# A change to a kernel

A Trainium2 kernel in raw Bass. Each change is traced through the code before it is run; then its result is given, and at the end why.

## The inputs

From the reference program:

~~~python
kernel_name = 'mk_adaln_attn_ffn_d1_seqx_r4_1d57a6'
~~~

The reference program's inputs, by name, type and shape:

~~~text
x: float32 [32, 64, 1024]
cond_128: float32 [32, 128]
fside_S_0: float32 [64]
L0_cond_W0: float32 [128, 128]
L0_cond_b0: float32 [128]
L0_cond_W1: float32 [128, 128]
L0_cond_b1: float32 [128]
L0_cond_W2: float32 [128, 8]
L0_cond_b2: float32 [8]
L0_cond_weight: float32 [8, 64, 64, 1]
L0_cond_bias_k: float32 [8, 64]
L0_attn_Wqkv: float32 [1024, 1088]
L0_attn_Wo: float32 [1024, 1024]
L0_cond2_weight: float32 [64, 16, 9]
L0_cond2_c_weight: float32 [64, 128]
L0_ffn_weight: float32 [1024, 1024]
L0_ffn_lora_A: float32 [8, 1024, 16]
L0_ffn_lora_B: float32 [8, 16, 1024]
L0_ffn_gw1: float32 [32, 1024]
L0_ffn_gb1: float32 [32]
L0_ffn_ln_gamma: float32 [32]
L0_ffn_ln_beta: float32 [32]
L0_ffn_gw2: float32 [8, 32]
L0_ffn_gb2: float32 [8]
~~~

## The kernel

This version passes the check below. Parts that the changes do not touch are left out, as marked.

~~~python
from contextlib import ExitStack
import numpy as np
import concourse.bass as bass
from concourse import mybir
F32 = mybir.dt.float32
F32R = mybir.dt.float32r
ALU = mybir.AluOpType
ACT = mybir.ActivationFunctionType
AX = mybir.AxisListType
P = 128
BS, CH, L = 32, 64, 1024
PAIRS = BS // 2
KC = L // P
NH, HD = 32, 32
QKV = NH * HD + 2 * HD
EX = 8
R = 16
GH = 4 * EX
LG = EX * R + GH
TAPS, PH = 9, 8
LP = L // PH
GROUPS = 4
GC = CH // GROUPS
Y_CUT = 416
N_TOK = BS * CH
CAPACITY = int(3.0 * N_TOK / EX)
XC = PH * (LP + 1)
HALF = 1024
NEG = -1e30
COND1 = BS + 2 * (P + 1)
COND2 = 2 * EX + 4 * CH
COND_ATT = 4
COND_ROWS = 8
COND_AGG = 5
GP = 4
GATE_PARTS = (7, 15, 27, 32)
def wait_past(eng, semaphore, value):
    if not isinstance(value, int) or value > 0:
        eng.wait_ge(semaphore, value)
def build(nc, xt, xp, cond1_d, cond2_d, c_w, wq, wkv, wo, tab, ident_d,
          conv_w, ffn_w, lg_w, lora_b, gate_c, out):
    agg_d = nc.dram_tensor("agg_d", (BS, CH, CH), F32, kind="Internal").ap()
    aggb_d = nc.dram_tensor("aggb_d", (PAIRS, P), F32, kind="Internal").ap()
    ctxb_d = nc.dram_tensor("ctxb_d", (PAIRS, P), F32, kind="Internal").ap()
    x1_d = nc.dram_tensor("x1_d", (PAIRS, P, XC), F32, kind="Internal").ap()
    ctx = ExitStack()
    with ctx:
        def sb(name, shape, dt=F32, stack=ctx):
            return stack.enter_context(nc.sbuf_tensor(name, shape, dt))
        def sem(name):
            return ctx.enter_context(nc.semaphore(name))
        weights = ExitStack()
        wq_hi = sb("wq_hi", [P, KC, QKV], F32R, weights)
# ... lines 54 to 61 left out
        ident = sb("ident", [P, P])
# ... lines 63 to 101 left out
        wsum = sb("wsum", [P, QKV], F32, early)
# ... lines 103 to 113 left out
        spare2 = sb("spare2", [P, 2, L], F32, early)
        early.close()
        at_hi = sb("at_hi", [P, KC, P], F32R, a_mem)
# ... lines 117 to 124 left out
        lgw = sb("lgw", [P, KC, LG])
# ... lines 126 to 142 left out
        cnt = sb("cnt", [P, 2, EX])
        allow = sb("allow", [P, 2, EX])
        wmix = sb("wmix", [P, PAIRS, EX])
        ones_c = sb("ones_c", [P, P])
# ... lines 147 to 150 left out
        places = [stage[:], x8a[:].rearrange(rows3)[:, 0:L], sc[:, 0:16, :].rearrange(rows3), sc[:, 16:32, :].rearrange(rows3),
                  pt[:, 0:8, :].rearrange(rows3), pt[:, 8:16, :].rearrange(rows3), xres[:].rearrange(rows3)[:, 0:L],
                  xt_sb[:].rearrange(rows3), y[:], spare[:],
                  spare2[:, 0, :], spare2[:, 1, :]]
        PLACE = [0, 1, 2, 3, 4, 5, 0, 1] + [6, 0, 1, 10, 11, 6, 0, 1] + [0, 7, 9, 8, 0, 7, 9, 8]
        def before_in_place(n):
            return max((m for m in range(n) if PLACE[m] == PLACE[n]), default=None)
        def landed(eng, n):
            eng.wait_ge(ld_stage[PLACE[n]], 16 * (PLACE[:n + 1].count(PLACE[n])))
        slot = [ctx.enter_context(nc.psum_tensor(f"slot{i}", [P, HALF], F32)) for i in range(3)]
        bank6 = ctx.enter_context(nc.psum_tensor("bank6", [P, 512], F32))
        bank7 = ctx.enter_context(nc.psum_tensor("bank7", [P, 512], F32))
        ld_cond1, ld_cond2, ld_const, ld_late = sem("ld_cond1"), sem("ld_cond2"), sem("ld_const"), sem("ld_late")
# ... lines 164 to 167 left out
        zeroed, cond_pe, cond_act, cond_dve = sem("zeroed"), sem("cond_pe"), sem("cond_act"), sem("cond_dve")
        agg_copied = sem("agg_copied")
        w_hi_done, w_lo_done, w_sum_done = sem("w_hi_done"), sem("w_lo_done"), sem("w_sum_done")
        wsum_kv, cs_psum, cs_ready = sem("wsum_kv"), sem("cs_psum"), sem("cs_ready")
        wkv_hi_done, wkv_lo_done, kv_ready = sem("wkv_hi_done"), sem("wkv_lo_done"), sem("kv_ready")
        x_hi_ready, x_lo_ready, y_psum, y_ready = sem("x_hi_ready"), sem("x_lo_ready"), sem("y_psum"), sem("y_ready")
        qt_psum, k_ready, qt_ready, vv_psum = sem("qt_psum"), sem("k_ready"), sem("qt_ready"), sem("vv_psum")
# ... lines 175 to 178 left out
        at_psum, at_hi_ready, at_lo_ready = sem("at_psum"), sem("at_hi_ready"), sem("at_lo_ready")
        wo_psum, x1_ready = sem("wo_psum"), sem("x1_ready")
        ld_lgw, ld_lb, ld_gc, st_out = sem("ld_lgw"), sem("ld_lb"), sem("ld_gc"), sem("st_out")
        ld_x8, ld_ctx, ld_x1r = ([sem(f"{n}{u}") for u in range(2)] for n in ("ld_x8", "ld_ctx", "ld_x1r"))
        conv_psum, cv_ready, cv_kept = sem("conv_psum"), sem("cv_ready"), sem("cv_kept")
        lg_psum, lg_ready = sem("lg_psum"), sem("lg_ready")
        gate_dve, gate_act, cnt_hot, cnt_psum, wmix_ready = sem("gate_dve"), sem("gate_act"), sem("cnt_hot"), sem("cnt_psum"), sem("wmix_ready")
# ... lines 186 to 189 left out
        LAST = PAIRS - 1
        flat = "p a b -> p (a b)"
        def in_blocks(t, h):
            return t[:, 4 * h:4 * h + 4, 1 - h:1 - h + LP]
        def product(s, h):
            return slot[s][:, 512 * h:512 * h + 512].rearrange("p (q k) -> p q k", q=PH // 2)
        block = ctx.enter_context(nc.Block())
        @block.sync
        def _(sp):
            sp.dma_start(cond1[:], cond1_d).then_inc(ld_cond1, 16)
            sp.dma_start(cond2[:], cond2_d).then_inc(ld_cond2, 16)
            sp.dma_start(xt_sb[:], xt[0]).then_inc(ld_xt, 16)
            sp.dma_start(wkv_sb[:], wkv).then_inc(ld_wkv, 16)
            sp.dma_start(ident[:], ident_d).then_inc(ld_const, 16)
            def stage_in(n, src):
                m = before_in_place(n)
                if m is not None:
                    sp.wait_ge(w_hi_done, m + 1)
                    sp.wait_ge(w_lo_done, m + 1)
                    if m < KC:
                        sp.wait_ge(w_sum_done, m + 1)
                sp.dma_start(places[PLACE[n]], src).then_inc(ld_stage[PLACE[n]], 16)
            for c in range(KC):
                stage_in(c, wq[c])
                if c == 1:
                    sp.dma_start(cw_sb[:], c_w).then_inc(ld_const, 16)
            sp.wait_ge(agg_copied, 1)
            for g in range(4):
                sp.dma_start(agg_d[:, GC * g:GC * g + GC, :].rearrange("b i o -> b (i o)"),
                             agg_sb[BS * g:BS * g + BS, :]).then_inc(st_rows, 16)
            sp.wait_ge(cond_dve, COND_ROWS)
            sp.dma_start(aggb_d.rearrange("n (b o) -> (n b) o", b=2), rows[:, 0, :]).then_inc(st_rows, 16)
            sp.dma_start(ctxb_d.rearrange("n (b o) -> (n b) o", b=2), rows[:, 1, :]).then_inc(st_rows, 16)
            sp.wait_ge(st_rows, 96)
            sp.wait_ge(zeroed, 4)
            def load_agg(n):
                for b in range(2):
                    for r in range(2):
                        sp.dma_start(bdagg[CH * b:CH * b + CH, b, r, :], agg_d[2 * n + b]).then_inc(ld_agg, 16)
                sp.dma_start(aggb[:], aggb_d[n].partition_broadcast(P)).then_inc(ld_aggb, 16)
            load_agg(0)
# ... lines 231 to 233 left out
            def next_x(n):
                sp.wait_ge(y_psum, n)
                sp.dma_start(xt_sb[:], xt[n]).then_inc(ld_xt, 16)
            def next_agg(n):
                sp.wait_ge(vv_psum, n)
                sp.wait_ge(qt_ready, n)
                load_agg(n)
            def residual(n):
                wait_past(sp, st_x1, 16 * n)
                sp.dma_start(xres[:].rearrange(flat), xp[n]).then_inc(ld_xres, 16)
            def store_x1(n):
                sp.wait_ge(x1_ready, n + 1)
                sp.dma_start(x1_d[n], xres[:].rearrange(flat)).then_inc(st_x1, 16)
            next_x(1)
            sp.wait_ge(cs_psum, 1)
# ... lines 249 to 255 left out
            sp.wait_ge(w_hi_done, 2 * KC)
            sp.wait_ge(w_lo_done, 2 * KC)
            residual(0)
            next_x(3)
            store_x1(0)
            def a_loads(i):
                next_agg(i + 1)
                residual(i - 1)
                next_x(i + 2)
                store_x1(i - 1)
# ... lines 266 to 268 left out
            residual(LAST - 2)
            for c in range(4):
                if c == 1:
                    sp.wait_ge(y_psum, PAIRS)
                if c == 3:
                    sp.wait_ge(qt_psum, PAIRS)
                stage_in(2 * KC + c, ffn_w[c])
            store_x1(LAST - 2)
            residual(LAST - 1)
            def load_conv(n, u):
                sp.dma_start((x8a, x8b)[u][:], x1_d[n].rearrange("(g c) (q k) -> (c q) g k", c=GC, q=PH)
                             ).then_inc(ld_x8[u], 16)
                sp.dma_start(ctxb[:, u, :], ctxb_d[n].partition_broadcast(P)).then_inc(ld_ctx[u], 16)
            for c in range(4, KC):
                stage_in(2 * KC + c, ffn_w[c])
            sp.dma_start(wc[:], conv_w).then_inc(ld_late, 16)
            sp.wait_ge(score_ready, 2 * PAIRS)
            load_conv(0, 0)
            load_conv(1, 1)
            store_x1(LAST - 1)
            residual(LAST)
            sp.dma_start(lgw[:], lg_w).then_inc(ld_lgw, 16)
            sp.wait_ge(w_hi_done, 2 * KC + 5)
            sp.wait_ge(w_lo_done, 2 * KC + 5)
            sp.dma_start(stage[:], lora_b).then_inc(ld_lb, 16)
            sp.wait_ge(conv_psum, 1)
            sp.wait_ge(cv_ready, 1)
            load_conv(2, 0)
            sp.wait_ge(conv_psum, 2)
            sp.wait_ge(cv_ready, 2)
            load_conv(3, 1)
            store_x1(LAST)
            sp.dma_start(gc[:], gate_c).then_inc(ld_gc, 16)
# ... lines 302 to 307 left out
            def load_x1r(n, u):
                sp.dma_start(x1r[:, u, :, :].rearrange(flat), x1_d[n]).then_inc(ld_x1r[u], 16)
            def store(n, u):
                sp.wait_ge(out_ready, n + 1)
                sp.dma_start(out[n], x1r[:, u, :, :].rearrange(flat)).then_inc(st_out, 16)
            sp.wait_ge(lg_psum, PAIRS)
            sp.wait_ge(cv_kept, PAIRS)
# ... lines 315 to 325 left out
        def _(pe):
            def split_product(dst, a_hi, a_lo, b_hi, b_lo, before=lambda c: None, whole=True):
                for c in range(KC):
                    before(c)
                    for t, (a, b) in enumerate(((a_hi, b_hi), (a_hi, b_lo), (a_lo, b_hi))):
                        at = 0
                        for d in dst:
                            m = pe.matmul(d, a(c), b[:, c, at:at + d.shape[1]],
                                          start=(c == 0 and t == 0), stop=(whole and c == KC - 1 and t == 2))
                            at += d.shape[1]
                return m
            def banks(s):
                return [slot[s][:, 0:512], slot[s][:, 512:1024]]
            pe.wait_ge(ld_cond1, 16)
            pe.matmul(bank7[:, 0:BS], w0_sb, emb_sb, start=True, stop=True).then_inc(cond_pe, 1)
            pe.wait_ge(cond_act, 1)
            pe.matmul(bank7[:, BS:2 * BS], w1_sb, h_sb[:, 0, :], start=True, stop=True).then_inc(cond_pe, 1)
            pe.wait_ge(cond_act, 2)
            pe.wait_ge(ld_cond2, 16)
            pe.matmul(bank7[0:BS, 64:64 + EX], h_sb[:, 1, :], w2_sb, start=True, stop=True).then_inc(cond_pe, 1)
            pe.wait_ge(cond_dve, COND_ATT)
            pe.wait_ge(ld_const, 32)
            pe.transpose(bank7[0:EX, 128:128 + BS], att[:], ident[0:BS, 0:BS]).then_inc(cond_pe, 1)
            pe.wait_ge(cond_dve, COND_ATT + 1)
            pe.wait_ge(zeroed, 4)
            pe.matmul(bank7[0:BS, 192:192 + CH], att_t[:], bk_sb[:, 0:CH], start=True, stop=True)
            pe.matmul(bank7[:, 256:256 + BS], bk_sb, att_t[:], start=True, stop=True)
            pe.matmul(bank7[0:BS, 320:320 + CH], ones[0:1, 0:BS], fs_sb, start=True, stop=False)
            pe.matmul(bank7[0:BS, 320:320 + CH], emb_sb, cwt_sb, start=False, stop=True).then_inc(cond_pe, 1)
            for k in range(2):
                for g in range(4):
# ... lines 357 to 359 left out
            m.then_inc(cond_pe, 1)
            def products(n, before=lambda c: None):
                pe.wait_ge(x_hi_ready, n + 1)
                pe.wait_ge(x_lo_ready, n + 1)
                split_product([slot[2][:, 0:Y_CUT], slot[2][:, 512:512 + Y_CUT], bank6[:, 0:QKV - 2 * Y_CUT]],
                              lambda c: x_hi[:, c, :], lambda c: x_lo[:, c, :], wq_hi, wq_lo, before
                              ).then_inc(y_psum, 1)
            def mix_q(n):
                pe.wait_ge(y_ready, n + 1)
                pe.wait_ge(ld_agg, 64 * (n + 1))
                for c in range(KC):
                    if c == 2 * Y_CUT // P:
                        pe.wait_ge(kv_ready, n + 1)
                    pe.matmul(slot[2][:, P * c:P * c + P].rearrange("p (b o) -> p b o", b=2),
                              y[:, P * c:P * c + P], bdagg[:, :, 0, :], start=True, stop=True)
                pe.matmul(bank6[:, 2 * P:3 * P].rearrange("p (b o) -> p b o", b=2), yk4[:, :, :].rearrange(flat),
                          bdagg[:, :, 0, :], start=True, stop=True).then_inc(qt_psum, 1)
            def mix_v(n):
                for b in range(2):
                    m = pe.matmul(bank7[:, HD * b:HD * b + HD], bdagg[:, b, :, :].rearrange(flat), yv[:],
                                  start=True, stop=True)
                m.then_inc(vv_psum, 1)
            def scores(i):
                pe.wait_ge(k_ready, i + 1)
                for hh in range(2):
                    if hh == 1:
                        pe.wait_ge(qt_ready, i + 1)
                    for c in range(4):
                        for b in range(2):
                            m = pe.matmul(slot[hh][CH * b:CH * b + CH, 256 * c:256 * c + 256],
                                          qt[:, 4 * hh + c, CH * b:CH * b + CH],
                                          bdk[:, b, :, :].rearrange(flat), start=True, stop=True)
                    m.then_inc(score_psum, 1)
            def turn_probs(i):
                for hh in range(2):
                    pe.wait_ge(prob_ready, 2 * i + hh + 1)
                    for k in range(8):
                        h = 16 * hh + 2 * k
                        m = pe.transpose(slot[hh][:, P * k:P * k + P], sc[:, h:h + 2, :].rearrange(flat), ident[:])
                    m.then_inc(pt_psum, 1)
            def attend(i):
                pe.wait_ge(pt_ready, 2 * i + 2)
                pe.wait_ge(bdv_ready, i + 1)
                for b in range(2):
                    for eo in range(2):
                        m = pe.matmul(slot[2][CH * eo:CH * eo + CH, 512 * b:512 * b + 512]
                                      .rearrange("p (c t) -> p c t", c=KC), bdv[:, b, :],
                                      pt[:, eo::2, CH * b:CH * b + CH], start=True, stop=True)
                m.then_inc(at_psum, 1)
            def project(n, s=1):
                pe.wait_ge(at_hi_ready, n + 1)
                pe.wait_ge(at_lo_ready, n + 1)
                split_product(banks(s), lambda c: at_hi[:, c, :], lambda c: at_lo[:, c, :], wo_hi, wo_lo
                              ).then_inc(wo_psum, 1)
            def chunk_split(c):
                pe.wait_ge(w_hi_done, c + 1)
                pe.wait_ge(w_lo_done, c + 1)
            pe.wait_ge(wkv_hi_done, 1)
            pe.wait_ge(wkv_lo_done, 1)
            products(0, chunk_split)
            mix_q(0)
            pe.wait_ge(cond_dve, COND_ROWS)
            mix_v(0)
            pe.wait_ge(wsum_kv, 2)
            pe.wait_ge(w_sum_done, KC)
            for c in range(KC):
                pe.matmul(bank7[:, 128 + c:129 + c], wsum[:, P * c:P * c + P], ones[:, 0:1], start=True, stop=True)
            pe.matmul(bank7[:, 136:137], wsumk4[:, :, :].rearrange(flat), ones[:, 0:1], start=True, stop=True)
            pe.matmul(bank7[:, 160:160 + HD], ones[:], wsum[:, L + HD:QKV], start=True, stop=True
                      ).then_inc(cs_psum, 1)
            def pair(i):
                wait_past(pe, x1_ready, i - 1)
                scores(i)
                wait_past(pe, at_lo_ready, i)
                products(i + 1)
                turn_probs(i)
                mix_q(i + 1)
                if not isinstance(i, int) or i > 0:
                    pe.wait_ge(pt_ready, 2 * i + 2)
                    if isinstance(i, int):
                        chunk_split(2 * KC - 1)
                    project(i - 1)
                pe.wait_ge(qt_ready, i + 2)
                attend(i)
                mix_v(i + 1)
            pe.wait_ge(agg_copied, 1)
            pair(0)
            pair(1)
            with pe.Fori(2, LAST) as i:
                pair(i)
            pe.wait_ge(x1_ready, LAST - 1)
            scores(LAST)
            project(LAST - 1, 2)
            turned = (bank6, bank7)
            def conv(i, u, dst):
                pe.wait_ge(ld_x8[u], 16 * (i + 1))
                for g in range(2 * GROUPS):
                    for s in range(2):
                        m = pe.matmul(dst[g], (x8a, x8b)[u][:, g, s:s + LP], wc[:, g % GROUPS, s, :],
                                      start=(s == 0), stop=(s == 1))
                m.then_inc(conv_psum, 1)
            def groups(t):
                return [t[:, P * g:P * g + P] for g in range(t.shape[1] // P)]
            def gate_and_lora(n, u):
                pe.wait_ge(cv_ready, n + 1)
                wait_past(pe, lg_ready, n - 1)
                for c in range(KC):
                    m = pe.matmul(turned[u][:, 0:LG], cv[:, u, c, :], lgw[:, c, :], start=(c == 0), stop=(c == KC - 1))
                m.then_inc(lg_psum, 1)
            pe.wait_ge(ld_late, 32)
            pe.wait_ge(qt_ready, PAIRS)
            pe.wait_ge(bdv_ready, PAIRS)
            conv(0, 0, groups(bank6) + groups(bank7))
            turn_probs(LAST)
            pe.wait_ge(x1_ready, LAST)
            attend(LAST)
            conv(0, 1, groups(slot[0]))
            project(LAST)
            pe.wait_ge(ld_lgw, 16)
            def two_pairs(i):
                for u in range(2):
                    pe.wait_ge(cv_ready, 2 * i + u + 1)
                    conv(i + 1, u, groups(slot[2 - 2 * u]))
                    gate_and_lora(2 * i + u, u)
            two_pairs(0)
            with pe.Fori(1, PAIRS // 2 - 1) as i:
                two_pairs(i)
            gate_and_lora(LAST - 1, 0)
            gate_and_lora(LAST, 1)
            def turn_weighted(n, u):
                pe.wait_ge(tmpw_ready, n + 1)
                wait_past(pe, tt_lo_ready, n - 1)
                pe.transpose(turned[u][:, 0:P], tmpw[:, u, :], ident[:]).then_inc(tt_psum, 1)
            def dense(n, u, s, before=lambda c: None):
                pe.wait_ge(cv_hi_ready, n + 1)
                pe.wait_ge(cv_lo_ready, n + 1)
                wait_past(pe, out_ready, n - 1)
                split_product(banks(s), lambda c: cv_hi[:, u, c, :], lambda c: cv_lo[:, u, c, :], wd_hi, wd_lo,
                              before, whole=False).then_inc(main_psum, 1)
            def lora(n, u, s):
                pe.wait_ge(tt_hi_ready, n + 1)
                pe.wait_ge(tt_lo_ready, n + 1)
                for t, (a, b) in enumerate(((tt_hi, lb_hi), (tt_hi, lb_lo), (tt_lo, lb_hi))):
                    for k, d in enumerate(banks(s)):
                        m = pe.matmul(d, a[:, u, :], b[:, 512 * k:512 * k + 512], start=False, stop=(t == 2))
                m.then_inc(lora_psum, 1)
            chunk_split(3 * KC - 1)
            pe.wait_ge(lb_hi_ready, 1)
            pe.wait_ge(lb_lo_ready, 1)
            pe.wait_ge(x1_ready, PAIRS)
            dense(0, 0, 2)
            pe.wait_ge(cnt_hot, 1)
            pe.wait_ge(lg_ready, PAIRS)
            pe.matmul(bank6[:, 256:256 + 2 * EX], ones_c[:], cnt[:, :, :].rearrange(flat), start=True, stop=True
                      ).then_inc(cnt_psum, 1)
            dense(1, 1, 1, lambda c: turn_weighted(c - 5, c - 5) if c in (5, 6) else None)
            lora(0, 0, 2)
            lora(1, 1, 1)
            with pe.Fori(1, PAIRS // 2) as i:
                for u in range(2):
                    dense(2 * i + u, u, u, lambda c: turn_weighted(2 * i + u, u) if c == 5 else None)
                    lora(2 * i + u, u, u)
        @block.scalar
        def _(act):
            act.wait_ge(zeroed, 4)
            act.activation(warm[:], ones[:, 0:1], ACT.Gelu)
            act.wait_ge(ld_cond1, 16)
            for t in range(2):
                act.wait_ge(cond_pe, t + 1)
                act.activation(h_sb[:, t, :], bank7[:, BS * t:BS * t + BS], ACT.Gelu, bias=(b0_sb, b1_sb)[t]
                               ).then_inc(cond_act, 1)
            act.wait_ge(cond_dve, 2)
            act.activation(att[:], att[:], ACT.Exp, bias=att_s[:, 0:1], accum_out=att_s[:, 1:2]).then_inc(cond_act, 1)
            def split_hi(n, dst, c):
                landed(act, n)
                act.activation(dst[:, c, 0:L], places[PLACE[n]], ACT.Copy).then_inc(w_hi_done, 1)
            def x_high(n):
                act.wait_ge(ld_xt, 16 * (n + 1))
                act.activation(x_hi[:], xt_sb[:], ACT.Copy).then_inc(x_hi_ready, 1)
            def y_copy(n):
                act.wait_ge(y_psum, n + 1)
                act.activation(y[:, 0:2 * Y_CUT].rearrange("p (k n) -> p k n", k=2),
                               slot[2][:].rearrange("p (k n) -> p k n", k=2)[:, :, 0:Y_CUT], ACT.Copy
                               ).then_inc(y_ready, 1)
                k_at = L - 2 * Y_CUT
                act.activation(y[:, 2 * Y_CUT:L], bank6[:, 0:k_at], ACT.Copy)
                act.activation(yk4[:], bank6[:, k_at:k_at + HD].unsqueeze(1).to_broadcast([P, 4, HD]), ACT.Copy)
                act.activation(yv[:], bank6[:, k_at + HD:k_at + 2 * HD], ACT.Copy).then_inc(kv_ready, 1)
            def exps(i):
                for hh in range(2):
                    act.wait_ge(shifted, 2 * i + hh + 1)
                    half = sc[:, 16 * hh:16 * hh + 16, :]
                    act.activation(half, half, ACT.Exp).then_inc(exp_ready, 1)
            def pt_copy(i):
                for hh in range(2):
                    act.wait_ge(pt_psum, 2 * i + hh + 1)
                    act.activation(pt[:, 8 * hh:8 * hh + 8, :], slot[hh][:].rearrange("p (h t) -> p h t", h=8),
                                   ACT.Copy).then_inc(pt_ready, 1)
            def at_high(i):
                act.wait_ge(at_psum, i + 1)
                act.activation(at_hi[:, :, :].rearrange("p c (b t) -> p b c t", b=2),
                               slot[2][:].rearrange("p (b c t) -> p b c t", b=2, c=KC), ACT.Copy
                               ).then_inc(at_hi_ready, 1)
            act.wait_ge(ld_wkv, 16)
            act.activation(wq_hi[:, :, L:QKV], wkv_sb[:], ACT.Copy).then_inc(wkv_hi_done, 1)
            x_high(0)
            split_hi(0, wq_hi, 0)
            split_hi(1, wq_hi, 1)
            act.wait_ge(cond_pe, COND_AGG + 1)
            act.activation(agg_sb[:], slot[0][:], ACT.Copy).then_inc(agg_copied, 1)
            for c in range(2, KC):
                split_hi(c, wq_hi, c)
            y_copy(0)
            act.wait_ge(st_rows, 96)
            x_high(1)
            for c in range(5):
                split_hi(KC + c, wo_hi, c)
            exps(0)
            y_copy(1)
            pt_copy(0)
            x_high(2)
            at_high(0)
            def pair(i):
                exps(i)
                if isinstance(i, int):
                    for c in range(5, KC):
                        split_hi(KC + c, wo_hi, c)
                y_copy(i + 1)
                pt_copy(i)
                x_high(i + 2)
                at_high(i)
            pair(1)
            with act.Fori(2, LAST - 1) as i:
                pair(i)
            exps(LAST - 1)
            y_copy(LAST)
            pt_copy(LAST - 1)
            for c in range(4):
                split_hi(2 * KC + c, wd_hi, c)
            at_high(LAST - 1)
            exps(LAST)
            for c in range(4, KC):
                split_hi(2 * KC + c, wd_hi, c)
            pt_copy(LAST)
            at_high(LAST)
            turned = (bank6, bank7)
            def keep(n, u):
                act.wait_ge(cv_ready, n + 1)
                act.activation(cv_all[:, bass.ds(n, 1), :, :], cv[:, u, :, :].unsqueeze(1), ACT.Copy).then_inc(cv_kept, 1)
            def lg_copy(n, u):
                act.wait_ge(lg_psum, n + 1)
                act.activation(lg_all[:, bass.ds(n, 1), :], turned[u][:, 0:LG].unsqueeze(1), ACT.Copy
                               ).then_inc(lg_ready, 1)
            def root(g):
                act.wait_ge(gate_dve, GATE_PARTS[3] * g + GATE_PARTS[0])
                act.activation(g_s[:, 2, :], g_s[:, 1, :], ACT.Sqrt).then_inc(gate_act, 1)
            def exp_gap(g):
                act.wait_ge(gate_dve, GATE_PARTS[3] * g + GATE_PARTS[2])
                act.activation(g_s[:, 5, :], g_s[:, 4, :], ACT.Exp).then_inc(gate_act, 1)
            def conv_high(n, u):
                wait_past(act, main_psum, n - 1)
                act.activation(cv_hi[:, u, :, :], cv_all[:, bass.ds(n, 1), :, :].rearrange("p a c t -> p (a c) t"),
                               ACT.Copy).then_inc(cv_hi_ready, 1)
            act.wait_ge(wo_psum, PAIRS)
            keep(0, 0)
            keep(1, 1)
            act.wait_ge(ld_lb, 16)
            act.activation(lb_hi[:], stage[:], ACT.Copy).then_inc(lb_hi_ready, 1)
            for n in range(GP):
                lg_copy(n, n % 2)
                keep(n + 2, n % 2)
            def group(g, last=False):
                root(g)
                for u in range(GP):
                    if u == 2:
                        exp_gap(g)
                    lg_copy(GP * g + GP + u, u % 2)
                    if not (last and u >= 2):
                        keep(GP * g + GP + 2 + u, u % 2)
# ... lines 639 to 646 left out
            def turned_high(n, u):
                act.wait_ge(tt_psum, n + 1)
                wait_past(act, lora_psum, n - 1)
                act.activation(tt_hi[:, u, :], turned[u][:, 0:P], ACT.Copy).then_inc(tt_hi_ready, 1)
            act.wait_ge(cv_kept, PAIRS)
            conv_high(2, 0)
# ... lines 653 to 660 left out
            turned_high(LAST, 1)
        @block.gpsimd
        def _(pool):
            for t, v in ((bdagg, 0.0), (bdk, 0.0), (bdv, 0.0), (ones, 1.0)):
                pool.memset(t[:], v).then_inc(zeroed, 1)
            def x_low(n):
                pool.wait_ge(x_hi_ready, n + 1)
                pool.tensor_tensor(x_lo[:], xt_sb[:], x_hi[:].bitcast(F32), ALU.subtract).then_inc(x_lo_ready, 1)
            x_low(0)
            for c in range(1, KC):
                landed(pool, c)
                if c == 1:
                    landed(pool, 0)
                    before = places[PLACE[0]]
                else:
                    pool.wait_ge(w_sum_done, c)
                    before = wsum[:, 0:L]
                pool.tensor_tensor(wsum[:, 0:L], before, places[PLACE[c]], ALU.add
                                   ).then_inc(w_sum_done, 2 if c == 1 else 1)
            pool.wait_ge(y_psum, 1)
            x_low(1)
            def shift_and_norm(i):
                for t, (ready, op, done) in enumerate(((max_ready, ALU.subtract, shifted), (rsum_ready, ALU.mult, prob_ready))):
                    v = (mx, rs)[t]
                    for hh in range(2):
                        pool.wait_ge(ready, 2 * i + hh + 1)
                        half = sc[:, 16 * hh:16 * hh + 16, :]
                        pool.tensor_tensor(half, half, v[:, 16 * hh:16 * hh + 16].unsqueeze(2)
                                           .to_broadcast([P, 16, CH]), op).then_inc(done, 1)
            with pool.Fori(0, LAST - 1) as i:
                shift_and_norm(i)
                x_low(i + 2)
            shift_and_norm(LAST - 1)
            shift_and_norm(LAST)
            def conv_low(n, u):
                pool.wait_ge(cv_hi_ready, n + 1)
                pool.tensor_tensor(cv_lo[:, u, :, :], cv_all[:, bass.ds(n, 1), :, :].rearrange("p a c t -> p (a c) t"),
                                   cv_hi[:, u, :, :].bitcast(F32), ALU.subtract).then_inc(cv_lo_ready, 1)
            def weigh(n, u):
                wait_past(pool, tt_psum, n - 1)
                pool.tensor_tensor(tmpw[:, u, :].rearrange("p (a e r) -> p a e r", a=1, r=R),
                                   lg_all[:, bass.ds(n, 1), 0:EX * R].rearrange("p a (e r) -> p a e r", r=R),
                                   wmix[:, bass.ds(n, 1), :].unsqueeze(3).to_broadcast([P, 1, EX, R]), ALU.mult
                                   ).then_inc(tmpw_ready, 1)
            conv_low(0, 0)
            conv_low(1, 1)
            pool.wait_ge(wmix_ready, 1)
            pool.wait_ge(lg_ready, PAIRS)
            weigh(0, 0)
            weigh(1, 1)
            with pool.Fori(1, PAIRS // 2) as i:
                for u in range(2):
                    conv_low(2 * i + u, u)
                    weigh(2 * i + u, u)
        @block.vector
        def _(dve):
            def cond(ins, value):
                ins.then_inc(cond_dve, 1)
                dve.wait_ge(cond_dve, value)
            dve.wait_ge(cond_pe, 3)
            dve.wait_ge(ld_cond2, 16)
# ... lines 722 to 728 left out
            dve.wait_ge(cond_pe, COND_AGG)
            dve.tensor_copy(rows[:, 0, :], bank7[0:BS, 192:192 + CH]).then_inc(cond_dve, 1)
            dve.tensor_copy(rows[:, 1, :], bank7[0:BS, 320:320 + CH]).then_inc(cond_dve, 1)
            dve.tensor_copy(aggb_c[:], bank7[:, 256:256 + BS]).then_inc(cond_dve, 1)
            def split_lo(n, dst_hi, dst_lo, c):
                dve.wait_ge(w_hi_done, n + 1)
                dve.tensor_tensor(dst_lo[:, c, 0:L], places[PLACE[n]], dst_hi[:, c, 0:L].bitcast(F32), ALU.subtract
                                  ).then_inc(w_lo_done, 1)
            dve.wait_ge(wkv_hi_done, 1)
            dve.tensor_tensor(wq_lo[:, :, L:QKV], wkv_sb[:], wq_hi[:, :, L:QKV].bitcast(F32), ALU.subtract
                              ).then_inc(wkv_lo_done, 1)
            split_lo(0, wq_hi, wq_lo, 0)
            split_lo(1, wq_hi, wq_lo, 1)
            for c in range(2, KC):
                split_lo(c, wq_hi, wq_lo, c)
            dve.tensor_reduce(wsum[:, L:QKV], wkv_sb[:].rearrange("p c n -> p n c"), AX.X, ALU.add).then_inc(wsum_kv, 1)
            dve.wait_ge(wsum_kv, 1)
            dve.tensor_copy(wsumk4[:], wsum[:, L:L + HD].unsqueeze(1).to_broadcast([P, 4, HD])).then_inc(wsum_kv, 1)
            dve.wait_ge(cs_psum, 1)
            dve.tensor_copy(cs_q[:], bank7[:, 128:128 + KC + 1]).then_inc(cs_ready, 1)
            dve.tensor_copy(cs_v[:], bank7[:, 160:160 + HD]).then_inc(cs_ready, 1)
            dve.wait_ge(cs_ready, 2)
            def mixed_q(n):
                dve.wait_ge(qt_psum, n + 1)
                dve.wait_ge(ld_aggb, 16 * (n + 1))
                for j in range(4):
                    q = slice(32 * j, 32 * j + 32)
                    dve.scalar_tensor_tensor(
                        out=bdk[q, :, j, :], in0=aggb[q, :].rearrange("p (b k) -> p b k", b=2),
                        scalar=cs_q[q, KC:KC + 1], in1=bank6[q, 2 * P:3 * P].rearrange("p (b k) -> p b k", b=2),
                        op0=ALU.mult, op1=ALU.add)
                for c in range(KC):
                    m = dve.scalar_tensor_tensor(out=qt[:, c, :], in0=aggb[:], scalar=cs_q[:, c:c + 1],
                                                 in1=slot[2][:, P * c:P * c + P], op0=ALU.mult, op1=ALU.add)
                    if c == KC // 2 - 1:
                        m.then_inc(k_ready, 1)
                m.then_inc(qt_ready, 1)
            def mixed_v(n):
                dve.wait_ge(vv_psum, n + 1)
                dve.tensor_copy(aggb_p[:], aggb_c[:, bass.ds(2 * n, 2)]).then_inc(aggb_picked, 1)
                dve.wait_ge(aggb_picked, n + 1)
                for b in range(2):
                    for r in range(2):
                        q = slice(CH * r, CH * r + CH)
                        last = dve.scalar_tensor_tensor(
                            out=bdv[q, b, HD * r:HD * r + HD], in0=cs_v[q, :], scalar=aggb_p[q, b:b + 1],
                            in1=bank7[q, HD * b:HD * b + HD], op0=ALU.mult, op1=ALU.add)
                last.then_inc(bdv_ready, 1)
            dve.wait_ge(zeroed, 4)
            dve.wait_ge(cond_dve, COND_ROWS)
            dve.wait_ge(ld_late, 16)
            mixed_q(0)
            mixed_v(0)
            def softmax_parts(i):
                for hh in range(2):
                    half = sc[:, 16 * hh:16 * hh + 16, :]
                    dve.wait_ge(score_psum, 2 * i + hh + 1)
                    dve.scalar_tensor_tensor(out=half, in0=slot[hh][:].rearrange("p (h k) -> p h k", h=16),
                                             scalar=HD ** -0.5, in1=tab_sb[:, 16 * hh:16 * hh + 16, :],
                                             op0=ALU.mult, op1=ALU.add).then_inc(score_ready, 1)
                    dve.wait_ge(score_ready, 2 * i + hh + 1)
                    dve.tensor_reduce(mx[:, 16 * hh:16 * hh + 16], half, AX.X, ALU.max).then_inc(max_ready, 1)
                for hh in range(2):
                    half = sc[:, 16 * hh:16 * hh + 16, :]
                    dve.wait_ge(exp_ready, 2 * i + hh + 1)
                    dve.tensor_reduce(sm[:, 16 * hh:16 * hh + 16], half, AX.X, ALU.add).then_inc(sum_ready, 1)
                    dve.wait_ge(sum_ready, 2 * i + hh + 1)
                    dve.reciprocal(rs[:, 16 * hh:16 * hh + 16], sm[:, 16 * hh:16 * hh + 16]).then_inc(rsum_ready, 1)
            def residual(n, s=1):
                dve.wait_ge(wo_psum, n + 1)
                dve.wait_ge(ld_xres, 16 * (n + 1))
                for h in range(2):
                    m = dve.tensor_tensor(in_blocks(xres, h), product(s, h), in_blocks(xres, h), ALU.add)
                m.then_inc(x1_ready, 1)
            def at_low(i):
                dve.wait_ge(at_hi_ready, i + 1)
                split = "p c (b t) -> p b c t"
                dve.tensor_tensor(at_lo[:, :, :].rearrange(split, b=2),
                                  slot[2][:].rearrange("p (b c t) -> p b c t", b=2, c=KC),
                                  at_hi[:, :, :].bitcast(F32).rearrange(split, b=2), ALU.subtract
                                  ).then_inc(at_lo_ready, 1)
            softmax_parts(0)
            for c in range(5):
                split_lo(KC + c, wo_hi, wo_lo, c)
            mixed_q(1)
            at_low(0)
            mixed_v(1)
            softmax_parts(1)
            for c in range(5, KC):
                split_lo(KC + c, wo_hi, wo_lo, c)
            mixed_q(2)
            residual(0)
            at_low(1)
            mixed_v(2)
            with dve.Fori(2, LAST - 1) as i:
# ... lines 824 to 836 left out
            for c in range(4, KC):
                split_lo(2 * KC + c, wd_hi, wd_lo, c)
                if c == 5:
                    residual(LAST - 1, 2)
            def conv_sum(n, u, parts=None):
                dve.wait_ge(conv_psum, n + 1)
                dve.wait_ge(ld_ctx[u], 16 * (n // 2 + 1))
                wait_past(dve, cv_kept, n - 1)
                wait_past(dve, lg_psum, n - 1)
                for k, t in enumerate(parts):
                    w = t.shape[1] // PH
                    m = dve.tensor_tensor(cv[:, u, :, w * k:w * k + w].rearrange("p c (g t) -> p c g t", t=GC),
                                          t.rearrange("p (g c t) -> p c g t", c=PH, t=GC),
                                          ctxb[:, u, w * k:w * k + w].rearrange("p (c g t) -> p c g t", c=1, t=GC)
                                          .to_broadcast([P, KC, w // GC, GC]), ALU.add)
                m.then_inc(cv_ready, 1)
# ... lines 853 to 859 left out
            def by(v, n):
                return v.unsqueeze(2).to_broadcast([P, GP, n])
            def gate(g, part):
                steps = [(0, *GATE_PARTS)[part]]
                def step(ins):
                    steps[0] += 1
                    ins.then_inc(gate_dve, 1)
                    dve.wait_ge(gate_dve, GATE_PARTS[3] * g + steps[0])
                tt = dve.tensor_tensor
                if part == 0:
                    dve.wait_ge(lg_ready, GP * g + GP)
                    step(tt(g_h[:], lg_all[:, bass.ds(GP * g, GP), EX * R:LG], gb1, ALU.add))
                    step(dve.tensor_reduce(mean, g_h[:], AX.X, ALU.add))
# ... lines 873 to 898 left out
                if part == 3:
                    dve.wait_ge(gate_act, 2 * g + 2)
                    step(dve.tensor_scalar(mean, gap_e, 1.0, None, ALU.add))
                    step(dve.reciprocal(top1, mean))
                    step(dve.tensor_scalar(top1, top1, 1.0 / R, None, ALU.mult))
                    step(tt(top2, top1, gap_e, ALU.mult))
                    dve.tensor_copy(hot[:, :, bass.ds(GP * g, GP), :], hot1[:])
                    for k, top in enumerate((top1, top2)):
                        last = tt(whot[:, k, bass.ds(GP * g, GP), :], hot1[:, k, :, :], by(top, EX), ALU.mult)
                    step(last)
                assert steps[0] == GATE_PARTS[part], steps
            dve.wait_ge(w_lo_done, 3 * KC)
            conv_sum(0, 0, (bank6[:], bank7[:]))
            at_low(LAST)
            conv_sum(1, 1, (slot[0][:],))
            residual(LAST)
            evens, odds = (slot[2][:],), (slot[0][:],)
            for n in range(2, 6):
                conv_sum(n, n % 2, (evens, odds)[n % 2])
                if n == 2:
                    dve.wait_ge(lb_hi_ready, 1)
                    dve.tensor_tensor(lb_lo[:], stage[:], lb_hi[:].bitcast(F32), ALU.subtract).then_inc(lb_lo_ready, 1)
            dve.wait_ge(ld_gc, 16)
            def group(g, last=False):
                for part in range(4):
                    gate(g, part)
                    if not (last and part >= 2):
                        conv_sum(GP * g + GP + 2 + part, part % 2, (evens, odds)[part % 2])
            with dve.Fori(0, PAIRS // GP - 2) as g:
                group(g)
# ... lines 929 to 932 left out
            for k in range(2):
                last = dve.tensor_reduce(cnt[:, k, :], hot[:, k, :, :].rearrange("p n e -> p e n"), AX.X, ALU.add)
            last.then_inc(cnt_hot, 1)
            dve.wait_ge(cnt_psum, 1)
            dve.tensor_scalar(allow[:], bank6[:, 256:256 + 2 * EX].rearrange("p (k e) -> p k e", k=2),
                              float(CAPACITY), None, ALU.is_le).then_inc(routed, 1)
            dve.wait_ge(routed, 1)
            dve.tensor_tensor(whot[:], whot[:], allow[:].unsqueeze(2).to_broadcast([P, 2, PAIRS, EX]), ALU.mult
                              ).then_inc(routed, 1)
            dve.wait_ge(routed, 2)
            dve.tensor_tensor(wmix[:], whot[:, 0, :, :], whot[:, 1, :, :], ALU.add).then_inc(wmix_ready, 1)
            def turned_low(n, u):
                dve.wait_ge(tt_hi_ready, n + 1)
                dve.tensor_tensor(tt_lo[:, u, :], (bank6, bank7)[u][:, 0:P], tt_hi[:, u, :].bitcast(F32), ALU.subtract
                                  ).then_inc(tt_lo_ready, 1)
            def out_sum(i, u, s):
                dve.wait_ge(lora_psum, 2 * i + u + 1)
                dve.wait_ge(ld_x1r[u], 16 * (i + 1))
                for h in range(2):
                    t = in_blocks(x1r[:, u, :, :], h)
                    m = dve.tensor_tensor(t, product(s, h), t, ALU.add)
                m.then_inc(out_ready, 1)
# ... lines 955 to 962 left out
def _phased(a):
    return a.reshape(*a.shape[:-1], LP, PH).swapaxes(-1, -2).reshape(a.shape)
def _blocked(a):
    p = _phased(a)
    return np.roll(p.reshape(*a.shape[:-1], PH, LP), PH // 2, -2).reshape(a.shape)
def _layout(i):
# ... lines 969 to 979 left out
    rest = (i["L0_cond_W2"], np.tile(i["L0_cond_b2"], (BS, 1)), i["L0_cond_bias_k"], i["L0_cond_bias_k"],
# ... lines 981 to 1002 left out
    def in_rows(m):
        return m.reshape(LP, PH, -1)
# ... lines 1005 to 1008 left out
    a["gate_c"] = np.tile(np.concatenate([i["L0_ffn_gb1"], i["L0_ffn_ln_gamma"], i["L0_ffn_ln_beta"],
# ... lines 1010 to 1012 left out
def kernel(**inputs):
# ... lines 1014 to 1018 left out
    for name, a in host.items():
        arrays[f"in_{name}"] = a
        args[name] = nc.dram_tensor(f"in_{name}", a.shape, mybir.dt.from_np(a.dtype), kind="ExternalInput").ap()
    out = nc.dram_tensor("out_0", (PAIRS, P, XC), F32, kind="ExternalOutput").ap()
# ... lines 1023 to 1027 left out
~~~

## The check

Each version is built for the chip and then run in the instruction-level simulator with its race detector on. The run must end, and the outputs must be finite and agree with the reference within bounds. A version can fail by a data race, a semaphore race, a deadlock, NaN or inf, wrong values, a read of memory that it has not written, or a refusal by the build. The simulator fills memory that was never written with NaN and refuses most reads of bytes that still belong to an earlier tile.

## Change 1, to the kernel above

~~~diff
--- before.py
+++ after.py
@@ -198,9 +198,9 @@
         def _(sp):
             sp.dma_start(cond1[:], cond1_d).then_inc(ld_cond1, 16)
             sp.dma_start(cond2[:], cond2_d).then_inc(ld_cond2, 16)
+            sp.dma_start(ident[:], ident_d).then_inc(ld_const, 16)
             sp.dma_start(xt_sb[:], xt[0]).then_inc(ld_xt, 16)
             sp.dma_start(wkv_sb[:], wkv).then_inc(ld_wkv, 16)
-            sp.dma_start(ident[:], ident_d).then_inc(ld_const, 16)
             def stage_in(n, src):
                 m = before_in_place(n)
                 if m is not None:
@@ -275,19 +275,24 @@
                 stage_in(2 * KC + c, ffn_w[c])
             store_x1(LAST - 2)
             residual(LAST - 1)
-            def load_conv(n, u):
+            def load_x8(n, u):
                 sp.dma_start((x8a, x8b)[u][:], x1_d[n].rearrange("(g c) (q k) -> (c q) g k", c=GC, q=PH)
                              ).then_inc(ld_x8[u], 16)
+            def load_conv(n, u):
+                load_x8(n, u)
+                load_ctx(n, u)
+            def load_ctx(n, u):
                 sp.dma_start(ctxb[:, u, :], ctxb_d[n].partition_broadcast(P)).then_inc(ld_ctx[u], 16)
             for c in range(4, KC):
                 stage_in(2 * KC + c, ffn_w[c])
             sp.dma_start(wc[:], conv_w).then_inc(ld_late, 16)
+            load_x8(0, 0)
             sp.wait_ge(score_ready, 2 * PAIRS)
-            load_conv(0, 0)
+            load_ctx(0, 0)
             load_conv(1, 1)
+            sp.dma_start(lgw[:], lg_w).then_inc(ld_lgw, 16)
             store_x1(LAST - 1)
             residual(LAST)
-            sp.dma_start(lgw[:], lg_w).then_inc(ld_lgw, 16)
             sp.wait_ge(w_hi_done, 2 * KC + 5)
             sp.wait_ge(w_lo_done, 2 * KC + 5)
             sp.dma_start(stage[:], lora_b).then_inc(ld_lb, 16)
@@ -384,6 +389,8 @@
                 for hh in range(2):
                     if hh == 1:
                         pe.wait_ge(qt_ready, i + 1)
+                        if isinstance(i, int) and i == 1:
+                            pe.wait_ge(at_lo_ready, 1)
                     for c in range(4):
                         for b in range(2):
                             m = pe.matmul(slot[hh][CH * b:CH * b + CH, 256 * c:256 * c + 256],
@@ -397,12 +404,12 @@
                         h = 16 * hh + 2 * k
                         m = pe.transpose(slot[hh][:, P * k:P * k + P], sc[:, h:h + 2, :].rearrange(flat), ident[:])
                     m.then_inc(pt_psum, 1)
-            def attend(i):
+            def attend(i, s=2):
                 pe.wait_ge(pt_ready, 2 * i + 2)
                 pe.wait_ge(bdv_ready, i + 1)
                 for b in range(2):
                     for eo in range(2):
-                        m = pe.matmul(slot[2][CH * eo:CH * eo + CH, 512 * b:512 * b + 512]
+                        m = pe.matmul(slot[s][CH * eo:CH * eo + CH, 512 * b:512 * b + 512]
                                       .rearrange("p (c t) -> p c t", c=KC), bdv[:, b, :],
                                       pt[:, eo::2, CH * b:CH * b + CH], start=True, stop=True)
                 m.then_inc(at_psum, 1)
@@ -417,16 +424,17 @@
             pe.wait_ge(wkv_hi_done, 1)
             pe.wait_ge(wkv_lo_done, 1)
             products(0, chunk_split)
-            mix_q(0)
-            pe.wait_ge(cond_dve, COND_ROWS)
-            mix_v(0)
             pe.wait_ge(wsum_kv, 2)
             pe.wait_ge(w_sum_done, KC)
+            pe.wait_ge(cond_dve, COND_ROWS)
             for c in range(KC):
                 pe.matmul(bank7[:, 128 + c:129 + c], wsum[:, P * c:P * c + P], ones[:, 0:1], start=True, stop=True)
             pe.matmul(bank7[:, 136:137], wsumk4[:, :, :].rearrange(flat), ones[:, 0:1], start=True, stop=True)
             pe.matmul(bank7[:, 160:160 + HD], ones[:], wsum[:, L + HD:QKV], start=True, stop=True
                       ).then_inc(cs_psum, 1)
+            mix_q(0)
+            pe.wait_ge(cs_ready, 2)
+            mix_v(0)
             def pair(i):
                 wait_past(pe, x1_ready, i - 1)
                 scores(i)
@@ -439,8 +447,11 @@
                     if isinstance(i, int):
                         chunk_split(2 * KC - 1)
                     project(i - 1)
-                pe.wait_ge(qt_ready, i + 2)
-                attend(i)
+                if isinstance(i, int) and i == 0:
+                    attend(0, 1)
+                else:
+                    pe.wait_ge(qt_ready, i + 2)
+                    attend(i)
                 mix_v(i + 1)
             pe.wait_ge(agg_copied, 1)
             pair(0)
@@ -472,16 +483,18 @@
             conv(0, 0, groups(bank6) + groups(bank7))
             turn_probs(LAST)
             pe.wait_ge(x1_ready, LAST)
-            attend(LAST)
-            conv(0, 1, groups(slot[0]))
+            conv(0, 1, groups(slot[2]))
+            attend(LAST, 0)
+            pe.wait_ge(ld_lgw, 16)
+            gate_and_lora(0, 0)
             project(LAST)
-            pe.wait_ge(ld_lgw, 16)
-            def two_pairs(i):
+            def two_pairs(i, first=False):
                 for u in range(2):
                     pe.wait_ge(cv_ready, 2 * i + u + 1)
-                    conv(i + 1, u, groups(slot[2 - 2 * u]))
-                    gate_and_lora(2 * i + u, u)
-            two_pairs(0)
+                    conv(i + 1, u, groups(slot[2 * u]))
+                    if not (first and u == 0):
+                        gate_and_lora(2 * i + u, u)
+            two_pairs(0, True)
             with pe.Fori(1, PAIRS // 2 - 1) as i:
                 two_pairs(i)
             gate_and_lora(LAST - 1, 0)
@@ -508,11 +521,15 @@
             pe.wait_ge(lb_lo_ready, 1)
             pe.wait_ge(x1_ready, PAIRS)
             dense(0, 0, 2)
-            pe.wait_ge(cnt_hot, 1)
-            pe.wait_ge(lg_ready, PAIRS)
-            pe.matmul(bank6[:, 256:256 + 2 * EX], ones_c[:], cnt[:, :, :].rearrange(flat), start=True, stop=True
-                      ).then_inc(cnt_psum, 1)
-            dense(1, 1, 1, lambda c: turn_weighted(c - 5, c - 5) if c in (5, 6) else None)
+            def routing(c):
+                if c == 2:
+                    pe.wait_ge(cnt_hot, 1)
+                    pe.wait_ge(lg_ready, PAIRS)
+                    pe.matmul(bank6[:, 256:256 + 2 * EX], ones_c[:], cnt[:, :, :].rearrange(flat),
+                              start=True, stop=True).then_inc(cnt_psum, 1)
+                if c in (6, 7):
+                    turn_weighted(c - 6, c - 6)
+            dense(1, 1, 1, routing)
             lora(0, 0, 2)
             lora(1, 1, 1)
             with pe.Fori(1, PAIRS // 2) as i:
@@ -555,19 +572,19 @@
                     act.wait_ge(pt_psum, 2 * i + hh + 1)
                     act.activation(pt[:, 8 * hh:8 * hh + 8, :], slot[hh][:].rearrange("p (h t) -> p h t", h=8),
                                    ACT.Copy).then_inc(pt_ready, 1)
-            def at_high(i):
+            def at_high(i, s=2):
                 act.wait_ge(at_psum, i + 1)
                 act.activation(at_hi[:, :, :].rearrange("p c (b t) -> p b c t", b=2),
-                               slot[2][:].rearrange("p (b c t) -> p b c t", b=2, c=KC), ACT.Copy
+                               slot[s][:].rearrange("p (b c t) -> p b c t", b=2, c=KC), ACT.Copy
                                ).then_inc(at_hi_ready, 1)
             act.wait_ge(ld_wkv, 16)
             act.activation(wq_hi[:, :, L:QKV], wkv_sb[:], ACT.Copy).then_inc(wkv_hi_done, 1)
             x_high(0)
-            split_hi(0, wq_hi, 0)
-            split_hi(1, wq_hi, 1)
+            for c in range(3):
+                split_hi(c, wq_hi, c)
             act.wait_ge(cond_pe, COND_AGG + 1)
             act.activation(agg_sb[:], slot[0][:], ACT.Copy).then_inc(agg_copied, 1)
-            for c in range(2, KC):
+            for c in range(3, KC):
                 split_hi(c, wq_hi, c)
             y_copy(0)
             act.wait_ge(st_rows, 96)
@@ -577,8 +594,9 @@
             exps(0)
             y_copy(1)
             pt_copy(0)
+            act.wait_ge(w_lo_done, KC + 5)
+            at_high(0, 1)
             x_high(2)
-            at_high(0)
             def pair(i):
                 exps(i)
                 if isinstance(i, int):
@@ -601,7 +619,7 @@
             for c in range(4, KC):
                 split_hi(2 * KC + c, wd_hi, c)
             pt_copy(LAST)
-            at_high(LAST)
+            at_high(LAST, 0)
             turned = (bank6, bank7)
             def keep(n, u):
                 act.wait_ge(cv_ready, n + 1)
@@ -667,7 +685,7 @@
                 pool.wait_ge(x_hi_ready, n + 1)
                 pool.tensor_tensor(x_lo[:], xt_sb[:], x_hi[:].bitcast(F32), ALU.subtract).then_inc(x_lo_ready, 1)
             x_low(0)
-            for c in range(1, KC):
+            for c in range(1, KC - 1):
                 landed(pool, c)
                 if c == 1:
                     landed(pool, 0)
@@ -743,6 +761,8 @@
                 split_lo(c, wq_hi, wq_lo, c)
             dve.tensor_reduce(wsum[:, L:QKV], wkv_sb[:].rearrange("p c n -> p n c"), AX.X, ALU.add).then_inc(wsum_kv, 1)
             dve.wait_ge(wsum_kv, 1)
+            dve.wait_ge(w_sum_done, KC - 1)
+            dve.tensor_tensor(wsum[:, 0:L], wsum[:, 0:L], places[PLACE[KC - 1]], ALU.add).then_inc(w_sum_done, 1)
             dve.tensor_copy(wsumk4[:], wsum[:, L:L + HD].unsqueeze(1).to_broadcast([P, 4, HD])).then_inc(wsum_kv, 1)
             dve.wait_ge(cs_psum, 1)
             dve.tensor_copy(cs_q[:], bank7[:, 128:128 + KC + 1]).then_inc(cs_ready, 1)
@@ -800,18 +820,18 @@
                 for h in range(2):
                     m = dve.tensor_tensor(in_blocks(xres, h), product(s, h), in_blocks(xres, h), ALU.add)
                 m.then_inc(x1_ready, 1)
-            def at_low(i):
+            def at_low(i, s=2):
                 dve.wait_ge(at_hi_ready, i + 1)
                 split = "p c (b t) -> p b c t"
                 dve.tensor_tensor(at_lo[:, :, :].rearrange(split, b=2),
-                                  slot[2][:].rearrange("p (b c t) -> p b c t", b=2, c=KC),
+                                  slot[s][:].rearrange("p (b c t) -> p b c t", b=2, c=KC),
                                   at_hi[:, :, :].bitcast(F32).rearrange(split, b=2), ALU.subtract
                                   ).then_inc(at_lo_ready, 1)
             softmax_parts(0)
             for c in range(5):
                 split_lo(KC + c, wo_hi, wo_lo, c)
             mixed_q(1)
-            at_low(0)
+            at_low(0, 1)
             mixed_v(1)
             softmax_parts(1)
             for c in range(5, KC):
@@ -909,10 +929,10 @@
                 assert steps[0] == GATE_PARTS[part], steps
             dve.wait_ge(w_lo_done, 3 * KC)
             conv_sum(0, 0, (bank6[:], bank7[:]))
-            at_low(LAST)
-            conv_sum(1, 1, (slot[0][:],))
+            conv_sum(1, 1, (slot[2][:],))
+            at_low(LAST, 0)
             residual(LAST)
-            evens, odds = (slot[2][:],), (slot[0][:],)
+            evens, odds = (slot[0][:],), (slot[2][:],)
             for n in range(2, 6):
                 conv_sum(n, n % 2, (evens, odds)[n % 2])
                 if n == 2:
~~~

### Trace

1. Hunks in order.
 - SP: the `ident` DMA moves ahead of `xt` and `wkv` (`ld_const`).
 - SP: `load_conv` is split; `load_x8(0, 0)` goes before `wait_ge(score_ready, 2 * PAIRS)`; the `lgw` DMA goes ahead of `store_x1(LAST - 1)`.
 - PE `scores`: extra `at_lo_ready` wait at i = 1, hh = 1.
 - PE `attend(i, s)`: pair 0 goes to slot[1], pair 15 to slot[0].
 - PE start: column-sum matmuls (bank7) before `mix_q(0)`; `cs_ready` wait before `mix_v(0)`.
 - PE tail: conv(0,1) to slot[2], before attend(15); `gate_and_lora(0,0)` before `project(15)`; even convs in slot[0], odd in slot[2].
 - PE: the count matmul moves inside `dense(1)` at c = 2, turns at c = 6, 7.
 - ACT: three splits before the `agg_sb` copy; `at_high(0, 1)` with a `w_lo_done` wait, before `x_high(2)`; `at_high(LAST, 0)`.
 - Pool sums chunks 0 to 6; DVE adds chunk 7 into `wsum`.
 - DVE: `at_low` takes s; `conv_sum(1,1)` before `at_low(15,0)`; `evens`/`odds` swapped.

2. `ident`. PE waits `ld_const, 32`, the full total of the `ident` and `cw_sb` DMAs, so issue order does not matter. The Trainium skill's DMA page says only the full count proves landing; 32 is that full count.

3. `load_x8(0, 0)` early. Does x8a still hold a staged chunk? `PLACE` gives place 1 at n = 1, 7, 10, 15 only. SP has already passed `w_hi_done, 2 * KC` and `w_lo_done, 2 * KC`, so n = 15 is consumed. Its summing readers finish before n = 10 is staged, through `w_sum_done` 8. The DRAM source `x1_d[0]` is complete: `residual(1)` waited `st_x1` 16 when only store 0 had been issued. Chunk 15 sat in x8a while attention buffers were live, so x8a is not storage of those. The context stays behind `score_ready`. Closed.

4. The sum on two engines. Pool: c = 1 raises `w_sum_done` by 2, then c = 2..6 bring it to 7. DVE waits `KC - 1` = 7, adds, and raises it to 8. Chunk 7 has landed for DVE: `split_lo(7)` waited `w_hi_done` 8, which ACT raised after `landed(act, 7)`. Chunk 10 overwrites place 1 only after `w_sum_done` 8, which now includes the DVE read. Chunk 9 needs 7, met by Pool's c = 6. Could an increment be ambiguous? DVE's increment follows its wait on all of Pool's, so no. Both inputs are full-partition SBUF fp32, legal for VectorE.

5. PE start. The column sums wait `wsum_kv` 2, `w_sum_done` 8 and `cond_dve` 8. COND_ATT + 1 = 5 plus three copies is 8, so the bank7 copies by DVE are over. Then mix_q(0) writes slot[2] and bank6 while DVE copies `cs_q`, `cs_v` from bank7: different banks. `pe.wait_ge(cs_ready, 2)` precedes mix_v(0)'s bank7 writes. Is there a cycle? DVE needs only `cs_psum` for the copies, and `cs_psum` needs Pool, DVE and ACT splits that do not wait on mix_q or mix_v. SP's `cs_psum` wait follows next_x(1), which needs y_psum 1. ACT's `st_rows` wait needs agg_copied and rows, both independent. No cycle.

6. ACT's third split before `agg_sb`. Chunk 2 goes to place 2 with no predecessor, so its DMA needs nothing from ACT's agg copy. Closed.

7. attend(0, 1). It waits `pt_ready` 2, so both pt_copy reads of slot[1] are over, and DVE's softmax read came before. The removed `qt_ready` 2 wait had three jobs to check.
 - bank7 for mix_v(1): DVE's mixed_v(0) is covered by `bdv_ready` 1 in attend.
 - slot[2]: attend no longer touches it. products(2) writes it after scores(1), which waits `qt_ready` 2.
 - at_hi storage: `early.close()` precedes at_hi, so at_hi may lie over spare2, places 10 and 11, chunks 11 and 12. DVE reads them in split_lo up to n = 12, making `w_lo_done` 13. The new `act.wait_ge(w_lo_done, KC + 5)` is 13. ACT's own reads are covered by that wait too, since each `split_lo` waited `w_hi_done`, and `wsum` readers on PE precede `at_psum`, since matmuls complete in program order per the Trainium skill's TensorE page.

8. slot[1] reuse. at_high(0,1) and at_low(0,1) read slot[1]; scores(1) writes it at hh = 1 after `at_lo_ready` 1. At hh = 0 it writes slot[0], released by pt_ready 2. project(0) comes later, after pt_ready 4. For a deadlock: at_low(0) follows mixed_q(1), which needs qt_psum 2 from pair 0, before scores(1). ACT's wait needs split_lo(12), after softmax_parts(0), which needs exps(0); ACT has issued that. No cycle. x_high(2) after at_high(0) still follows y_psum 2, so x_hi is free.

9. Tail banks. project(14,2) fills slot[2]; DVE residual(14,2) reads it; PE waits x1_ready 15, then conv(0,1) writes slot[2]. attend(15, 0) waits pt_ready 32, so slot[0] is free. DVE reads bank6/bank7 in conv_sum(0), slot[2] in conv_sum(1), slot[0] in at_low(15,0): the sources match. gate_and_lora(0,0) waits cv_ready 1 before bank6. project(15) uses slot[1], free since pt_ready. conv(1,0) overwrites slot[0] after project(15) waited at_hi_ready 16 and at_lo_ready 16. conv(1,1) overwrites slot[2] after cv_ready 2.

10. Tail cycle check. conv_sum(1) needs ld_ctx[1] and conv_psum 2, produced before attend(15). at_low(15) then needs at_hi_ready 16, from attend(15), which does not wait on DVE's at_low. gate_and_lora(0,0) needs ld_lgw, issued after score_ready 32, and cv_ready 1. lg_psum order remains 0, 1, and `first and u == 0` skips exactly the duplicate. Nothing hangs.

11. Loop and end. Middle trip i = 3: conv(4,0) is n = 8 into slot[0] after cv_ready 7, that is conv_sum(6) read slot[0]. Odd n use slot[2] likewise. Last: dense(0,0,2) writes slot[2], now last read by conv_sum(15); gate_and_lora(15,1) waited cv_ready 16 first. dense(2) uses slot[0], last read by conv_sum(14). Closed.

12. Routing inside dense(1). The sums open in slot[1]; the count matmul starts in bank6, another bank, so `first_mm` there clears none of dense's bits. turn_weighted at c = 6 needs tmpw_ready, hence wmix_ready, hence cnt_psum, issued at c = 2 on the same queue. It also follows DVE's bank6 read in `allow`. dense(1) at c = 0 needs cv_hi_ready 2 and cv_lo_ready 2; Pool does both conv_low before waiting wmix_ready. ACT's first conv_high calls are partly left out.

13. Storage left out. `lgw` now lands after score_ready 32 without x1_ready 15, and cv[:, 1] is written before attend(15) may have read pt and bdv. Which closed buffers lie under them is in omitted lines. lgw was already unordered with at_high(15) and project(15), so it is not over their storage; cv[:, 0] was already written before attend(15). The product and score operands are dead at score_ready 32. Nothing printed shows an overlap.

14. Weighing. Step 7's at_hi write is the riskiest new access, closed by `act.wait_ge(w_lo_done, KC + 5)`; slot[1] is closed by the added at_lo_ready wait in scores. Residual risk is the hidden storage under lgw and cv, which would show as a data race. The forecast is a pass.

Verdict before the run: it passes the check (chance of passing: 80 in 100).

### Result

The version passed the check.

## Why change 1 passed

A near version failed with a data race:

~~~text
RaceCondition: Single-core race (core 0)
WRITE(at_hi) without proper synchronization with prior op READ(spare2) which is DVE instruction #51, but this WRITE is only synchronized with DVE instructions through #47.
Prior Instruction I-2198 : DVE TensorTensor wait:S[w_hi_done]>=12 out=[dt.float32r@wo_lo_set+3072:[[8192, 128], [1, 1024]]] in=[dt.float32@spare2_set:[[2048, 128], [1, 1024]], dt.float32@wo_hi_set+3072:[[8192, 128], [1, 1024]]] op=AluOpType.subtract  update:S[w_lo_done]++1
[cut]
~~~

From that version to this one:

~~~diff
--- before.py
+++ after.py
@@ -595,4 +595,5 @@
             y_copy(1)
             pt_copy(0)
+            act.wait_ge(w_lo_done, KC + 5)
             at_high(0, 1)
             x_high(2)
~~~

The riskiest place is ACT's `at_high(0, 1)`, which writes `at_hi`. `early.close()` frees `spare2` just before `at_hi` is allocated, and the near version's message confirms that a write of `at_hi` conflicts with a DVE read of `spare2`. That read is the `split_lo` subtract waiting `w_hi_done` >= 12: n = 11, the chunk staged in place 10.

Before the change, the conflict was covered indirectly. `attend(0)` waited `qt_ready` 2, which DVE raises in `mixed_q(1)`, after `split_lo` for n = 8 to 12. `at_psum` then carried that order to ACT. The change moves pair 0's attend to slot[1] and drops that wait for i = 0; `attend(0, 1)` keeps only `pt_ready` 2 and `bdv_ready` 1, and neither proves those splits done. The message says the write was synchronized with DVE only through #47, while the read is #51.

`act.wait_ge(w_lo_done, KC + 5)` waits for 13 increments: 8 for the first weights plus 5 for n = 8 to 12, so both `spare2` reads (n = 11, 12) have finished. It is the only line by which the versions differ. The rule, that a write over reused bytes must be ordered after their last read, comes from the message; the reuse shows in the code.

On a chip. No chip run of this version is shown, and a pass in the simulator leaves that open.

The trace in hindsight. Step 7 decided it: it found `at_hi` over `spare2`, counted `w_lo_done` to 13 and named the wait. It has one slip, "both pt_copy reads of slot[1]": `pt_copy(0)` reads `slot[hh]`, so only its second copy reads slot[1]; `pt_ready` 2 still covers it. Step 13 says "`lgw` now lands after score_ready 32 without x1_ready 15". `lgw` already came after `load_conv(1, 1)`, but behind `store_x1(LAST - 1)`, whose `x1_ready` wait is 15; that much is right. Its next claim, "lgw was already unordered with at_high(15) and project(15), so it is not over their storage", holds too: before the change nothing ordered the `lgw` DMA against either, and that version passed with the race detector on. The lines around the allocation of `lgw` are left out, so the claim is inferred from that pass, not read from the layout. Step 13 rested on left-out lines, as did part of step 12 (`conv_high`). The pass settles, for the simulator, the doubts about `lgw` and `cv`.

To carry over. When a change removes a semaphore wait because one buffer moved, list every other reuse that the wait ordered indirectly, including SBUF freed by a closed stack and reallocated, and count a replacement wait up to the last reader.
